# A change to a kernel

A Trainium2 kernel in raw Bass for eight cores. Each change is traced through the code before it is run; then its result is given, and at the end why.

## The inputs

From the reference program:

~~~python
kernel_name = 'mk_xattn_ffn_d2_seqx_r8_2bdd24'
~~~

The reference program's inputs, by name, type and shape, before any split over the cores:

~~~text
x: float32 [4, 256, 256]
ctx_1024: float32 [4, 256, 128]
mask_BxS2_bf1: bool [4, 256]
L0_xattn_Wq: float32 [256, 2048]
L0_xattn_Wk: float32 [128, 1024]
L0_xattn_Wv: float32 [128, 1024]
L0_xattn_Wo: float32 [2048, 256]
L0_ffn_gate_w: float32 [8, 256]
L0_ffn_w_gate: float32 [8, 256, 176]
L0_ffn_w_up: float32 [8, 256, 176]
L0_ffn_w_down: float32 [8, 176, 256]
L0_ffn_shgate_w: float32 [256]
L0_ffn_shw_gate: float32 [256, 352]
L0_ffn_shw_up: float32 [256, 352]
L0_ffn_shw_down: float32 [352, 256]
L1_xattn_in_proj_w: float32 [256, 128]
L1_xattn_conv_w: float32 [256, 1, 4]
L1_xattn_conv_b: float32 [256]
L1_xattn_x_proj_w: float32 [40, 256]
L1_xattn_dt_proj_w: float32 [256, 8]
L1_xattn_dt_proj_b: float32 [256]
L1_xattn_A_log: float32 [256, 16]
L1_xattn_D: float32 [256]
L1_ffn_gate_w: float32 [256, 768]
L1_ffn_up_w: float32 [256, 768]
L1_ffn_down_w: float32 [768, 256]
L1_ffn_gate_scale: float32 [768]
L1_ffn_up_scale: float32 [768]
L1_ffn_down_scale: float32 [256]
~~~

## The kernel

This version passes the check below. Parts that the changes do not touch are left out, as marked.

~~~python
from contextlib import ExitStack
import concourse.bass as bass
from concourse import mybir
F32 = mybir.dt.float32
BF16 = mybir.dt.bfloat16
U8 = mybir.dt.uint8
I32 = mybir.dt.int32
ALU = mybir.AluOpType
ACT = mybir.ActivationFunctionType
AX = mybir.AxisListType
P = 128
CORES = 8
B, T, D = 4, 256, 256
C = 128
HEADS, G = 16, 8
DB = D // P
ST = T // P
TB = T // P
OWN, OTHER = 0, 1
E, HE, HS = 8, 176, 352
CH = 2 * HE
CHUNKS = (E * HE + HS) // CH
CB = -(-CH // P)
CH_LAST = CH - (CB - 1) * P
DOWN_AT = 2 * DB * CH
# ... lines 26 to 29 left out
ROUND = 768
ROUNDS = 3 * PART1 // ROUND
NS, RANK, TAPS = 16, 8, 4
XP = RANK + 2 * NS
ET = 2
PAIRS = NS // 2
BC = 4
BC_TURNS = 2
EPS = 1e-5
MASKED = 1e30
LOG1P = [0.9999999705406568, -0.49999501516786626, 0.3331927134249427, -0.2484436989243044, 0.19111431080478863,
         -0.13674769705383674, 0.07836166801762622, -0.02958850739253811, 0.005253457797007794]
SMALL = [
# ... lines 43 to 46 left out
EARLY = 4
SMALL_AT = {}
SMALL_COLS = 0
# ... lines 50 to 52 left out
ROUNDS_ATT = G + 2
PAIR_IN_ROUND = (None, None, 0, 1, 2, 3, 4, 5, 6, None)
LAST_PAIR_AT_ITEM = 1
FILLS = 8
FILL_BANK = (3, 4, 5, 6, 7, 5, 6, 7)
LATE = 1
SHARED = CHUNKS - 1
CHUNK_ORDER = (SHARED, 0, 1, 2, 3)
ITEMS = [(OTHER, k) for k in CHUNK_ORDER] + [(OWN, k) for k in CHUNK_ORDER]
ITEMS_OF = [[m for m, (tb, _) in enumerate(ITEMS) if tb == block] for block in (OWN, OTHER)]
ROUND_ORDER = (4, 5, 0, 1, 2, 3)
ROUND_STEPS = [(n, step) for n in ROUND_ORDER for step in range(4)]
ROUND_AT_ITEM = (2, 2, 4, 4, 4, 3, 3, 2, 0, 0)
assert sum(ROUND_AT_ITEM) == len(ROUND_STEPS)
ROUNDER = 1.5 * 2.0 ** 20
WARM = (4, 4, 1)
Z_OTHER_AT_ITEM = 8
def build_program(nc, x, ctx_t, ctx_seq, wkv, wq, wo, ffn0, ffn1, small, mask, down_scale, bc_rows, out):
    stack = ExitStack()
    with stack:
        def sb(name, shape, dt=F32):
            return stack.enter_context(nc.sbuf_tensor(name, shape, dt))
        def sem(name):
            return stack.enter_context(nc.semaphore(name))
        sm = sb("sm", [P, SMALL_COLS])
        xs = sb("xs", [P, TB, D])
        ctx = sb("ctx", [P, T])
        seq = sb("seq", [P, T])
# ... lines 81 to 90 left out
        PR = 2
        prob = sb("prob", [P, PR, 2, TB, T])
        ot = sb("ot", [P, G, 2, T])
        s_min = sb("s_min", [P, HEADS * TB])
        s_sum = sb("s_sum", [P, HEADS * TB])
        s_inv = sb("s_inv", [P, HEADS * TB])
        kt = sb("kt", [P, G, T])
        vv = sb("vv", [P, ST, G * P])
        pt = sb("pt", [P, 2, ST, 2, T])
        qt = sb("qt", [P, 2, 2, T])
        xn = sb("xn", [P, TB, D])
        bn = sb("bn", [P, TB, 6])
        mv = sb("mv", [P, TB, 2])
        rstd = sb("rstd", [P, TB])
        neg_half = sb("neg_half", [P, TB])
        half_ident = sb("half_ident", [P, P])
        xc_th = sb("xc_th", [P, 2, ET, T])
        xc, th = xc_th[:, 0, :, :], xc_th[:, 1, :, :]
        uu = sb("uu", [P, ET, T])
        dtt = sb("dtt", [P, ET, T])
        dtu = sb("dtu", [P, ET, T])
        da = sb("da", [P, 2, 2, ET, T])
        ring = sb("ring", [P, 2, 2, ET, T])
        ypair = sb("ypair", [P, 2, ET, P])
        ys = sb("ys", [P, ET, P])
        yz = sb("yz", [P, ET, P])
        xp_rows = sb("xp_rows", [XP, T])
        b_rows = sb("b_rows", [P, BC_TURNS * BC, T])
        c_rows = sb("c_rows", [P, BC_TURNS * BC, P])
        acoef = sb("acoef", [P, ET, NS])
        dhalf = sb("dhalf", [P, ET])
        lg = sb("lg", [P, 10])
        ex = sb("ex", [P, TB, 10])
        gt, eq = sb("gt", [P, E, E]), sb("eq", [P, E, E])
        rk = sb("rk", [P, E])
        r1 = sb("r1", [P, 1])
        cm = sb("cm", [P, TB, 10])
        gcoef, ucoef = sb("gcoef", [P, J1]), sb("ucoef", [P, J1])
        largest = sb("largest", [P, 2, ROUNDS])
        nan_flag = sb("nan_flag", [P, 1])
        HID, HT = 4, 2
        hid = prob[:, :, :, :, :].rearrange("p a h t n -> p (a h t n)")[:, 0:HID * CB * P].rearrange("p (k n) -> p k n", k=HID)
        kt_flat = kt[:, :, :].rearrange("p g t -> p (g t)")
        expo, nan_part = kt_flat[:, 0:ROUND], kt_flat[:, ROUND:2 * ROUND]
        hidt = pt[:, :, :, :, :].rearrange("p a s h t -> p (a s h t)")[:, 0:HT * CB * P].rearrange("p (k b t) -> p k b t", k=HT, b=CB)
        qt_flat = qt[:, :, :, :].rearrange("p a h t -> p (a h t)")
        x_left = qt_flat[:, 0:D].rearrange("p (d t) -> p d t", d=DB)
        x_parts = [qt_flat[:, D + i * P:D + (i + 1) * P].bitcast(BF16).rearrange("p (d t) -> p d t", d=DB) for i in range(3)]
        ring_flat = ring[:, :, :, :, :].rearrange("p a n e l -> p (a n e l)")
        hid1 = ring_flat[:, 0:HID1].rearrange("p (j n) -> p j n", j=J1)
        round16 = [raw1[k].bitcast(BF16) for k in range(2)]
        bank = [stack.enter_context(nc.psum_tensor(f"bank{i}", [P, 512], F32)) for i in range(8)]
        sums = [bank[1], bank[0]]
        misc = bank[1]
        tile1 = lambda n, j, count=1: bank[2 + 2 * (j // 2) + n][:, j % 2 * P:(j % 2 + count) * P]
        kt_fill = lambda i: kt[:, 2 * i:2 * i + 2, :].rearrange("p g t -> p (g t)")
        vv_fill = lambda i: vv[:, (i - 4) // 2, (i - 4) % 2 * 512:((i - 4) % 2 + 1) * 512]
        def small_(name):
            a, b = SMALL_AT[name]
            return sm[:, a:b]
        ident, in_w, xp_w, dt_w = (small_(n) for n in ("ident", "in_w", "xp_w", "dt_w"))
        conv_w, conv_b, dt_b, d_skip = (small_(n) for n in ("conv_w", "conv_b", "dt_b", "d_skip"))
        past_flag, route_w = small_("past_flag"), small_("route_w")
        early_in, small_in, seq_in, ctx_in, x_in, wk_in, wv_in, mask_in, dsc_in, wo_in = (
            sem(n) for n in ("early_in", "small_in", "seq_in", "ctx_in", "x_in", "wk_in", "wv_in", "mask_in", "dsc_in", "wo_in"))
        wq_in = [sem(f"wq_in{i}") for i in range(4)]
        w0_in = [sem(f"w0_in{k}") for k in range(CHUNKS)]
        ffn1_in = [sem(f"ffn1_in{i}") for i in range(3)]
        rows_out, out_done = sem("rows_out"), sem("out_done")
        bc_in = [sem(f"bc_in{i}") for i in range(NS // BC)]
        a_chain, v_chain, g_chain = sem("a_chain"), sem("v_chain"), sem("g_chain")
        mv_ready, rstd_ready, xn_ready, xt_filled, xt_ready = (
            sem(n) for n in ("mv_ready", "rstd_ready", "xn_ready", "xt_filled", "xt_ready"))
        in_filled, conv_done, pre_tanh, pre_u, xp_filled, xp_ready, dt_filled, dt_read, pre_e, dt_ready, a_exp, coef_ready = (
            sem(n) for n in ("in_filled", "conv_done", "pre_tanh", "pre_u", "xp_filled", "xp_ready", "dt_filled",
                             "dt_read", "pre_e", "dt_ready", "a_exp", "coef_ready"))
        da_zero, da_ready, dbu_ready, scanned, times_c, y_init, y_added, y_done, yz_ready, yt_filled = (
            sem(n) for n in ("da_zero", "da_ready", "dbu_ready", "scanned", "times_c", "y_init", "y_added", "y_done", "yz_ready", "yt_filled"))
        fill_done, fill_copied, mbias_ready, many_ready = (sem(n) for n in ("fill_done", "fill_copied", "mbias_ready", "many_ready"))
        q_filled, q_ready = sem("q_filled"), sem("q_ready")
        s_filled, s_masked, p_exp, p_norm, t_filled, pt_ready, v_filled, ot_ready = (
            sem(n) for n in ("s_filled", "s_masked", "p_exp", "p_norm", "t_filled", "pt_ready", "v_filled", "ot_ready"))
        o_summed = [sem("o_summed_own"), sem("o_summed_other")]
        half_ready, xs_kept, y_times_z = sem("half_ready"), sem("xs_kept"), sem("y_times_z")
        lg_filled, lg_copied, eq_ready, lg_ready, lg_exp, shared_exp, pad_zero = (
            sem(n) for n in ("lg_filled", "lg_copied", "eq_ready", "lg_ready", "lg_exp", "shared_exp", "pad_zero"))
        g_filled, u_filled, h_tanh, cm_ready, h_ready, ht_filled, ht_ready, d_done = (
            sem(n) for n in ("g_filled", "u_filled", "h_tanh", "cm_ready", "h_ready", "ht_filled", "ht_ready", "d_done"))
        nan_ready = sem("nan_ready")
        z_tanh, round_step, q1_ready, x_middle, x_low, down_by_row, down_by_column = (
            sem(n) for n in ("z_tanh", "round_step", "q1_ready", "x_middle", "x_low", "down_by_row", "down_by_column"))
        g1_filled, u1_filled, h1_tanh, h1_ready, d1_done, out_ready = (
            sem(n) for n in ("g1_filled", "u1_filled", "h1_tanh", "h1_ready", "d1_done", "out_ready"))
        LN_ATT, LN_MOE_OTHER, LN_MOE_OWN, LN_Z_OTHER, LN_Z_OWN, LN_FP8 = range(6)
        XT_ATT, XT_OTHER, XT_OWN, XT_FP8 = range(4)
        side = lambda tb: 1 if tb == OTHER else 2
        BOTH = (OWN, OTHER)
        block = stack.enter_context(nc.Block())
        @block.sync
        def _(sp):
# ... lines 191 to 193 left out
            sp.dma_start(wq_sb[:, 0, :, 0:4 * P], wq[0][:, :, 0:4 * P]).then_inc(wq_in[0], 16)
            sp.dma_start(mask_sb[:, :], mask.unsqueeze(0).to_broadcast([P, T])).then_inc(mask_in, 16)
            sp.dma_start(wkv_sb[:, G * P:], wkv[:, G * P:]).then_inc(wv_in, 16)
            sp.dma_start(wq_sb[:, 0, :, 4 * P:8 * P], wq[0][:, :, 4 * P:8 * P]).then_inc(wq_in[1], 16)
            def bc_load(k):
                n, turn = slice(k * BC, (k + 1) * BC), slice(k % BC_TURNS * BC, (k % BC_TURNS + 1) * BC)
                if k >= BC_TURNS:
                    sp.wait_ge(times_c, (k - BC_TURNS + 1) * BC // 2)
                sp.dma_start(b_rows[:, turn, :], bc_rows[n, :].unsqueeze(0).to_broadcast([P, BC, T])).then_inc(bc_in[k], 16)
                sp.dma_start(c_rows[:, turn, :], bc_rows[NS + k * BC:NS + (k + 1) * BC, T - P:T].unsqueeze(0)
                             .to_broadcast([P, BC, P])).then_inc(bc_in[k], 16)
            def w0_load(k):
                sp.dma_start(w0[k][:, :], ffn0[k]).then_inc(w0_in[k], 16)
# ... lines 207 to 216 left out
            for k in (2, 0, 1):
                sp.dma_start(raw1[k], ffn1[k]).then_inc(ffn1_in[k], 16)
            sp.dma_start(dscale[:, :], down_scale.unsqueeze(0).to_broadcast([P, D])).then_inc(dsc_in, 16)
            sp.wait_ge(fill_done, FILLS)
            w0_load(CHUNK_ORDER[-1])
# ... lines 222 to 227 left out
        def _(pe):
            mm, transpose = nc.tensor.matmul, nc.tensor.transpose
            def ln_transpose(n, target, blocks):
                pe.wait_ge(xn_ready, n + 1)
                for d in range(DB):
                    for i, tb in enumerate(blocks):
                        at = (d * len(blocks) + i) * P
                        last = transpose(target[:, at:at + P], xn[:, tb, d * P:(d + 1) * P], ident)
                last.then_inc(xt_filled, 1)
            def fill(i):
                b = bank[FILL_BANK[i]]
                if FILL_BANK[i] in FILL_BANK[:i]:
                    pe.wait_ge(fill_copied, max(j for j in range(i) if FILL_BANK[j] == FILL_BANK[i]) + 1)
                if i < 4:
                    for g in (2 * i, 2 * i + 1):
                        last = mm(b[:, g % 2 * T:(g % 2 + 1) * T], wkv_sb[:, g * P:(g + 1) * P], ctx[:, :], start=True, stop=True)
                else:
                    t, half = divmod(i - 4, 2)
                    last = mm(b[:, :], ctx[:, t * P:(t + 1) * P], wkv_sb[:, G * P + half * 512:G * P + (half + 1) * 512],
                              start=True, stop=True)
                last.then_inc(fill_done, 1)
            def keep_clock(n):
                for _ in range(n):
                    mm(bank[2][:, 0:P], half_ident[:, :], half_ident[:, :], start=True, stop=True)
            def dt_rows():
                pe.wait_ge(pre_u, ET)
                pe.wait_ge(small_in, 16)
                for e in range(ET):
                    last = mm(misc[0:XP, 0:T], xp_w[:, e * XP:(e + 1) * XP], uu[:, e, :], start=e == 0, stop=e == ET - 1)
                last.then_inc(xp_filled, 1)
            def dt_steps():
                pe.wait_ge(xp_ready, 1)
                for e in range(ET):
                    last = mm(misc[:, e * T:(e + 1) * T], dt_w[0:RANK, e * P:(e + 1) * P], xp_rows[0:RANK, :], start=True, stop=True)
                last.then_inc(dt_filled, 1)
            def queries(g):
                half, at = divmod(g, G // 2)
                pe.wait_ge(wq_in[g // 2], 16)
                if g == 0:
                    pe.wait_ge(xt_ready, XT_ATT + 1)
                else:
                    pe.wait_ge(q_ready, g)
                for h in range(2):
                    w = slice((2 * at + h) * P, (2 * at + h + 1) * P)
                    for d in range(DB):
                        last = mm(bank[2][:, h * T:(h + 1) * T], wq_sb[:, half, d, w], xnt[:, d, :], start=d == 0, stop=d == DB - 1)
                last.then_inc(q_filled, 1)
            def scores(g):
                pe.wait_ge(q_ready, g + 1)
                for h in range(2):
                    if g == 0:
                        pe.wait_ge(fill_copied, h + 1)
                    else:
                        pe.wait_ge(s_masked, 2 * (g - 1) + h + 1)
                    if g in (1, 2, 3) and h == 0:
                        pe.wait_ge(fill_copied, g // 2 * 2 + 2)
                    for tb in range(TB):
                        last = mm(bank[3 + h][:, tb * T:(tb + 1) * T], qt[:, g % 2, h, tb * P:(tb + 1) * P], kt[:, g, :], start=True, stop=True)
                    last.then_inc(s_filled, 1)
            def prob_transposes(g):
                for h in range(2):
                    if g == 0:
                        pe.wait_ge(fill_copied, 6 + h)
                    else:
                        pe.wait_ge(pt_ready, 2 * (g - 1) + h + 1)
                    pe.wait_ge(p_norm, 2 * g + h + 1)
                    for s in range(ST):
                        for tb in range(TB):
                            at = (s * TB + tb) * P
                            last = transpose(bank[5 + h][:, at:at + P], prob[:, g % PR, h, tb, s * P:(s + 1) * P], ident)
                    last.then_inc(t_filled, 1)
            def values(g):
                pe.wait_ge(pt_ready, 2 * (g + 1))
                if g:
                    pe.wait_ge(ot_ready, g)
                else:
                    pe.wait_ge(fill_copied, FILLS)
                for s in range(ST):
                    last = mm(bank[7][:, :], vv[:, s, g * P:(g + 1) * P], pt[:, g % 2, s, :, :].rearrange("p h t -> p (h t)"),
                              start=s == 0, stop=s == ST - 1)
                last.then_inc(v_filled, 1)
            def outputs(g, tb):
                pe.wait_ge(ot_ready, g + 1)
                if g == 0:
                    pe.wait_ge(wo_in, 16)
                    pe.wait_ge(dt_read, ET)
                for h in range(2):
                    last = mm(sums[tb][:, 0:D], ot[:, g, h, tb * P:(tb + 1) * P], wo_sb[:, 2 * g + h, :],
                              start=g == 0 and h == 0, stop=g == G - 1 and h == 1)
                last.then_inc(o_summed[tb], 1)
# ... lines 318 to 358 left out
            def tokens_of(tb):
                ln_transpose(LN_MOE_OTHER if tb == OTHER else LN_MOE_OWN, bank[6 if tb == OTHER else 7], (tb,))
            def logits_of(tb):
                pe.wait_ge(xt_ready, 1 + side(tb))
                for d in range(DB):
                    last = mm(sums[tb][:, 0:10], xnt[:, d, tb * P:(tb + 1) * P], route_w[:, d * 10:(d + 1) * 10], start=d == 0, stop=d == DB - 1)
                last.then_inc(lg_filled, 1)
            def gate_up(m):
                tb, k = ITEMS[m]
                pe.wait_ge(w0_in[k], 16)
                if m >= 2:
                    pe.wait_ge(h_ready, m - 1)
                for n, filled in enumerate((g_filled, u_filled)):
                    for d in range(DB):
                        at = (n * DB + d) * CH
                        last = mm(bank[2 + 2 * n + m % 2][:, 0:CH], xnt[:, d, tb * P:(tb + 1) * P], w0[k][:, at:at + CH],
                                  start=d == 0, stop=d == DB - 1)
                    last.then_inc(filled, 1)
            def hid_transposes(m):
                pe.wait_ge(h_ready, m + 1)
                if m >= 2:
                    pe.wait_ge(ht_ready, m - 1)
                if m == 0:
                    pe.wait_ge(pad_zero, 1)
                for n in range(CB):
                    last = transpose(bank[6 + m % 2][:, n * P:(n + 1) * P], hid[:, m % HID, n * P:(n + 1) * P], ident)
                last.then_inc(ht_filled, 1)
            def down(m):
                tb, k = ITEMS[m]
                pe.wait_ge(ht_ready, m + 1)
                if m == ITEMS_OF[tb][0]:
                    pe.wait_ge(lg_copied, side(tb))
                for n in range(CB):
                    rows = P if n < CB - 1 else CH_LAST
                    last = mm(sums[tb][:, 0:D], hidt[0:rows, m % HT, n, :], w0[k][0:rows, DOWN_AT + n * D:DOWN_AT + (n + 1) * D],
                              start=m == ITEMS_OF[tb][0] and n == 0, stop=m == ITEMS_OF[tb][-1] and n == CB - 1)
                last.then_inc(d_done, 1)
# ... lines 396 to 399 left out
            M = len(ITEMS)
# ... lines 401 to 428 left out
            pe.wait_ge(round_step, len(ROUND_STEPS))
            def hidden_part(pair, n, i):
                if i:
                    pe.wait_ge((x_middle, x_low)[i - 1], 1)
                for j in (2 * pair, 2 * pair + 1):
                    for d in range(DB):
                        at = 2 * d * ROUND + j * P
                        last = mm(tile1(n, j), round16[n][:, at:at + P], x_parts[i][:, d, :],
                                  start=i == 0 and d == 0 and j % 2 == 0, stop=i == 2 and d == DB - 1 and j % 2 == 1)
                if i == 2:
                    last.then_inc((g1_filled, u1_filled)[n], 1)
            pe.wait_ge(xt_ready, XT_FP8 + 1)
            for pair in range(2):
                for n in range(2):
                    hidden_part(pair, n, 0)
            for pair in range(J1 // 2):
                for n in range(2):
                    for i in range(0 if pair == 2 else 1, 3):
                        hidden_part(pair, n, i)
            pe.wait_ge(down_by_row, 2)
            for j in range(J1):
# ... lines 450 to 453 left out
        def _(act):
            chain = [0]
            def link(ins):
                chain[0] += 1
                ins.then_inc(a_chain, 1)
                act.wait_ge(a_chain, chain[0])
            def copy(dst, src, scale=1.0):
                return nc.scalar.activation(dst, src, ACT.Copy, scale=scale)
# ... lines 462 to 465 left out
            def fill_copy(i):
                act.wait_ge(fill_done, i + 1)
                if i < 4:
                    copy(kt_fill(i), bank[FILL_BANK[i]][:, :]).then_inc(fill_copied, 1)
                else:
                    if i == 4:
                        act.wait_ge(many_ready, 1)
                    copy(vv_fill(i), bank[FILL_BANK[i]][:, :], scale=mask_any[:, 0:1]).then_inc(fill_copied, 1)
            def q_copy(g):
                act.wait_ge(q_filled, g + 1)
                if g >= 2:
                    act.wait_ge(s_filled, 2 * (g - 1))
                copy(qt[:, g % 2, :, :].rearrange("p h t -> p (h t)"), bank[2][:, :]).then_inc(q_ready, 1)
            def softplus_parts():
                act.wait_ge(dt_filled, 1)
                for e in range(ET):
                    last = nc.scalar.activation(th[:, e, :], misc[:, e * T:(e + 1) * T], ACT.Abs, bias=dt_b[:, e:e + 1])
                link(last)
                nc.scalar.activation(dtt[:, :, :], th[:, :, :], ACT.Exp, scale=-1.0).then_inc(pre_e, 1)
                for e in range(ET):
                    nc.scalar.activation(xc[:, e, :], misc[:, e * T:(e + 1) * T], ACT.Relu, bias=dt_b[:, e:e + 1]).then_inc(dt_read, 1)
            def own_inputs():
                act.wait_ge(coef_ready, 1)
                for e in range(ET):
                    nc.scalar.activation(ys[:, e, :], uu[:, e, T - P:T], ACT.Copy, scale=dhalf[:, e:e + 1]).then_inc(y_init, 1)
            def decay(p, i):
                v = 2 * p + i
                if p == 0 and i == 0:
                    act.wait_ge(dt_ready, 1)
                    act.wait_ge(da_zero, 1)
                if p >= 2 and i == 0:
                    act.wait_ge(scanned, p - 1)
                for e in range(ET):
                    nc.scalar.activation(da[:, p % 2, i, e, 1:T], dtt[:, e, 1:T], ACT.Exp, scale=acoef[:, e, v:v + 1]).then_inc(da_ready, 1)
            def prob_exp(g, h):
                act.wait_ge(s_masked, 2 * g + h + 1)
                for tb in range(TB):
                    i = (2 * g + h) * TB + tb
                    p = prob[:, g % PR, h, tb, :]
                    last = nc.scalar.activation(p, p, ACT.Exp, bias=s_min[:, i:i + 1], scale=-1.0, accum_out=s_sum[:, i:i + 1])
                last.then_inc(p_exp, 1)
            def pt_copy(g):
                for h in range(2):
                    act.wait_ge(t_filled, 2 * g + h + 1)
                    if g >= 2 and h == 0:
                        act.wait_ge(v_filled, g - 1)
                    copy(pt[:, g % 2, :, h, :], bank[5 + h][:, :].rearrange("p (s t) -> p s t", s=ST)).then_inc(pt_ready, 1)
            def ot_copy(g):
                act.wait_ge(v_filled, g + 1)
                copy(ot[:, g, :, :].rearrange("p h t -> p (h t)"), bank[7][:, :]).then_inc(ot_ready, 1)
# ... lines 516 to 527 left out
            for r in range(ROUNDS_ATT):
                pair = PAIR_IN_ROUND[r + 1] if r + 1 < ROUNDS_ATT else PAIRS - 1
                if r < G:
                    prob_exp(r, 0)
# ... lines 532 to 541 left out
                if r == 0:
# ... lines 543 to 545 left out
                    own_inputs()
                if pair is not None:
                    decay(pair, 0)
                if r >= 2:
                    ot_copy(r - 2)
                if pair is not None:
                    decay(pair, 1)
                if 1 <= r <= G:
                    pt_copy(r - 1)
            def tokens_copy(tb):
                act.wait_ge(xt_filled, (XT_OTHER if tb == OTHER else XT_OWN) + 1)
                copy(xnt[:, :, tb * P:(tb + 1) * P], bank[6 if tb == OTHER else 7][:, 0:D].rearrange("p (d t) -> p d t", d=DB)).then_inc(xt_ready, 1)
            def logits_exp(tb):
                act.wait_ge(lg_filled, side(tb))
                nc.scalar.activation(ex[:, tb, E:E + 1], sums[tb][:, E:E + 1], ACT.Exp, scale=-1.0).then_inc(shared_exp, 1)
            def gate_exp(tb):
                act.wait_ge(lg_ready, side(tb))
                nc.scalar.activation(ex[:, tb, 0:E], lg[:, 0:E], ACT.Exp).then_inc(lg_exp, 1)
            def hid_tanh(m):
                act.wait_ge(g_filled, m + 1)
                if m == 0:
                    act.wait_ge(pad_zero, 1)
                if m >= HID:
                    act.wait_ge(ht_filled, m - HID + 1)
                nc.scalar.activation(hid[:, m % HID, 0:CH], bank[2 + m % 2][:, 0:CH], ACT.Tanh, scale=0.5).then_inc(h_tanh, 1)
            def hid_copy(m):
                act.wait_ge(ht_filled, m + 1)
                if m >= HT:
                    act.wait_ge(d_done, m - HT + 1)
                copy(hidt[:, m % HT, :, :].rearrange("p b t -> p (b t)"), bank[6 + m % 2][:, 0:CB * P]).then_inc(ht_ready, 1)
            def z_gate(tb, n):
                act.wait_ge(xn_ready, n + 1)
                nc.scalar.activation(yz[:, tb, :], xn[:, tb, 0:P], ACT.Tanh, scale=0.5).then_inc(z_tanh, 1)
            def scale_rows(half):
                act.wait_ge(down_by_column, half + 1)
                for j in range(half * J1 // 2, (half + 1) * J1 // 2):
                    w = raw1[2][:, j * D:(j + 1) * D]
                    last = nc.scalar.activation(w, w, ACT.Identity, scale=ucoef[:, j:j + 1])
                last.then_inc(down_by_row, 1)
# ... lines 585 to 610 left out
        def _(dve):
            v_ = nc.vector
            chain = [0]
            def link(ins):
                chain[0] += 1
                ins.then_inc(v_chain, 1)
                dve.wait_ge(v_chain, chain[0])
            def statistics(n, blocks, source=None):
                for tb in blocks:
                    last = v_.bn_stats(bn[:, tb, :], xs[:, tb, :] if source is None else source)
                link(last)
                for tb in blocks:
                    last = v_.bn_aggr(mv[:, tb, :], bn[:, tb, :])
                link(last)
                at = slice(blocks[0], blocks[-1] + 1)
                v_.tensor_scalar(rstd[:, at].unsqueeze(2), mv[:, at, 1:2], EPS, None, ALU.add).then_inc(mv_ready, 1)
            def normalise(n, blocks, columns=D):
                dve.wait_ge(rstd_ready, n + 1)
                for tb in blocks:
                    last = v_.tensor_scalar(xn[:, tb, 0:columns], xs[:, tb, 0:columns], mv[:, tb, 0:1], rstd[:, tb:tb + 1], ALU.subtract, ALU.mult)
                last.then_inc(xn_ready, 1)
            def conv(e):
                dve.wait_ge(in_filled, 1)
                w = conv_w[:, e * TAPS:(e + 1) * TAPS]
                i = misc[:, e * T:(e + 1) * T]
                link(v_.tensor_scalar(xc[:, e, :], i, w[:, TAPS - 1:TAPS], conv_b[:, e:e + 1], ALU.mult, ALU.add))
                for back in range(1, TAPS):
                    o = xc[:, e, back:T]
                    last = v_.scalar_tensor_tensor(o, i[:, 0:T - back], w[:, TAPS - 1 - back:TAPS - back], o, ALU.mult, ALU.add)
                    if back < TAPS - 1:
                        link(last)
                last.then_inc(conv_done, 1)
            def gated_inputs(e):
                dve.wait_ge(pre_tanh, e + 1)
                v_.scalar_tensor_tensor(uu[:, e, :], th[:, e, :], 1.0, xc[:, e, :], ALU.add, ALU.mult).then_inc(pre_u, 1)
            def coefficients():
                dve.wait_ge(a_exp, 1)
                v_.tensor_scalar(acoef[:, :, :], acoef[:, :, :], -1.0, None, ALU.mult)
                v_.tensor_scalar(gcoef[:, :], small_("g_scale"), -0.5, None, ALU.mult)
                v_.scalar_tensor_tensor(ucoef[:, :], small_("g_scale"), -0.5, small_("u_scale"), ALU.mult, ALU.mult)
                v_.tensor_scalar(half_ident[:, :], ident, 0.5, None, ALU.mult).then_inc(half_ready, 1)
                v_.tensor_scalar(dhalf[:, :], d_skip, 0.5, None, ALU.mult).then_inc(coef_ready, 1)
            def mask_parts():
                dve.wait_ge(mask_in, 16)
                v_.reduce_max(mask_any[:, :], mask_sb[:, :], AX.X).then_inc(many_ready, 1)
                v_.tensor_scalar(mask_bias[:, :], mask_sb[:, :], 1.0, MASKED, ALU.subtract, ALU.mult).then_inc(mbias_ready, 1)
            SOFTPLUS_AT = (0, 3, 6, len(LOG1P))
            def softplus(part):
                if part == 0:
                    dve.wait_ge(pre_e, 1)
                for c in LOG1P[::-1][SOFTPLUS_AT[part]:SOFTPLUS_AT[part + 1]]:
                    if c == LOG1P[-1]:
                        link(v_.tensor_scalar(dtu[:, :, :], dtt[:, :, :], c, None, ALU.mult))
                    else:
                        link(v_.scalar_tensor_tensor(dtu[:, :, :], dtu[:, :, :], c, dtt[:, :, :], ALU.add, ALU.mult))
            def steps_of_time():
                dve.wait_ge(dt_read, ET)
                link(v_.tensor_tensor(dtt[:, :, :], dtu[:, :, :], xc[:, :, :], ALU.add))
                v_.scalar_tensor_tensor(dtu[:, :, 0:T - P], dtt[:, :, 0:T - P], past_flag, uu[:, :, 0:T - P], ALU.mult, ALU.mult)
                v_.tensor_tensor(dtu[:, :, T - P:T], dtt[:, :, T - P:T], uu[:, :, T - P:T], ALU.mult).then_inc(dt_ready, 1)
            def times_b(p):
                if p == 0:
                    dve.wait_ge(dt_ready, 1)
                if 2 * p % BC == 0:
                    dve.wait_ge(bc_in[2 * p // BC], 32)
                if p >= 2:
                    dve.wait_ge(times_c, p - 1)
                if p >= 3:
                    dve.wait_ge(y_added, p - 2)
                at = 2 * p % (BC_TURNS * BC)
                v_.tensor_tensor(ring[:, p % 2, :, :, :], dtu[:, :, :].unsqueeze(1).to_broadcast([P, 2, ET, T]),
                                 b_rows[:, at:at + 2, :].unsqueeze(2).to_broadcast([P, 2, ET, T]), ALU.mult).then_inc(dbu_ready, 1)
            def scan(p):
                chained = ring[:, p % 2, :, :, :].rearrange("p n e l -> p (n e l)")
                dve.wait_ge(da_ready, 2 * ET * (p + 1))
                dve.wait_ge(dbu_ready, p + 1)
                v_.tensor_tensor_scan(chained, da[:, p % 2, :, :, :].rearrange("p n e l -> p (n e l)"), chained, 0.0,
                                      ALU.mult, ALU.add).then_inc(scanned, 1)
            def multiply_c(p):
                dve.wait_ge(scanned, p + 1)
                own = ring[:, p % 2, :, :, T - P:T]
                at = 2 * p % (BC_TURNS * BC)
                v_.tensor_tensor(own if p else ypair[:, :, :, :], own, c_rows[:, at:at + 2, :].unsqueeze(2).to_broadcast([P, 2, ET, P]),
                                 ALU.mult).then_inc(times_c, 1)
            def add_y(p):
                dve.wait_ge(times_c, p + 1)
                if p >= 2:
                    dve.wait_ge(y_added, p - 1)
                v_.tensor_tensor(ypair[:, :, :, :], ypair[:, :, :, :], ring[:, p % 2, :, :, T - P:T], ALU.add).then_inc(y_added, 1)
            def sum_y():
                dve.wait_ge(y_init, ET)
                dve.wait_ge(y_added, PAIRS - 1)
                link(v_.tensor_tensor(ys[:, :, :], ys[:, :, :], ypair[:, 0, :, :], ALU.add))
                v_.tensor_tensor(ys[:, :, :], ys[:, :, :], ypair[:, 1, :, :], ALU.add).then_inc(y_done, 1)
            def mask_scores(g):
                if g == 0:
                    dve.wait_ge(mbias_ready, 1)
                for h in range(2):
                    if g >= PR:
                        dve.wait_ge(t_filled, 2 * (g - PR) + h + 1)
                    dve.wait_ge(s_filled, 2 * g + h + 1)
                    for tb in range(TB):
                        i = (2 * g + h) * TB + tb
                        last = v_.tensor_tensor_reduce(
                            out=prob[:, g % PR, h, tb, :], in0=bank[3 + h][:, tb * T:(tb + 1) * T], in1=mask_bias[:, :],
                            scale=-(float(P) ** -0.5), scalar=3.0e38, op0=ALU.add, op1=ALU.min, accum_out=s_min[:, i:i + 1])
                    last.then_inc(s_masked, 1)
            def normalise_scores(g):
                i = 2 * TB * g
                dve.wait_ge(p_exp, 2 * (g + 1))
                link(v_.reciprocal(s_inv[:, i:i + 2 * TB], s_sum[:, i:i + 2 * TB]))
                for h in range(2):
                    for tb in range(TB):
                        n = i + h * TB + tb
                        p = prob[:, g % PR, h, tb, :]
                        last = v_.tensor_scalar(p, p, s_inv[:, n:n + 1], None, ALU.mult)
                    last.then_inc(p_norm, 1)
            def rounding(i):
                n, step = ROUND_STEPS[i]
                k, at = divmod(n * ROUND, PART1)
                w = raw1[k][:, at:at + ROUND]
                if step == 0:
                    dve.wait_ge(ffn1_in[k], 16)
                if i:
                    dve.wait_ge(round_step, i)
                if step == 0:
                    last = v_.tensor_scalar(expo.bitcast(I32), w.bitcast(I32), 0x7F800000, None, ALU.bitwise_and)
                elif step == 1:
                    last = v_.tensor_scalar(expo, expo, 2.0 ** -6, ROUNDER, ALU.max, ALU.mult)
                elif step == 2:
                    last = v_.tensor_tensor_reduce(out=w, in0=w, in1=expo, scale=1.0, scalar=0.0, op0=ALU.add, op1=ALU.max,
                                                   accum_out=largest[:, 0, n:n + 1])
                else:
                    rounded = round16[k][:, 2 * at:2 * at + ROUND] if k < 2 else w
                    last = v_.tensor_tensor_reduce(out=rounded, in0=expo, in1=w, scale=1.0, scalar=0.0, op0=ALU.subtract, op1=ALU.max,
                                                   accum_out=largest[:, 1, n:n + 1])
                last.then_inc(round_step, 1)
            def overflow_flag():
                dve.wait_ge(round_step, len(ROUND_STEPS))
                both = largest[:, :, 0:2 * PART1 // ROUND]
                link(v_.tensor_scalar(both[:, 0, :], both[:, 0, :], 256.0 * ROUNDER, None, ALU.subtract))
                link(v_.tensor_tensor(both[:, 0, :], both[:, 0, :], both[:, 1, :], ALU.max))
                link(v_.reduce_max(nan_flag[:, :], both[:, 0, :], AX.X))
                v_.tensor_scalar(nan_flag[:, :], nan_flag[:, :], 7.3e35, 0.0, ALU.mult, ALU.mult).then_inc(nan_ready, 1)
            def heads_sum(tb, n):
                dve.wait_ge(o_summed[tb], G)
                link(v_.tensor_tensor(xs[:, tb, :], xs[:, tb, :], sums[tb][:, 0:D], ALU.add))
                statistics(n, (tb,))
            dve.wait_ge(x_in, 16)
            statistics(LN_ATT, BOTH)
            mask_parts()
            normalise(LN_ATT, BOTH)
            dve.wait_ge(early_in, 16)
            conv(0)
            conv(1)
            gated_inputs(0)
            gated_inputs(1)
            for r in range(ROUNDS_ATT):
                pair = PAIR_IN_ROUND[r]
                if r < G:
                    mask_scores(r)
                if r == 0:
                    coefficients()
                    normalise_scores(0)
                    softplus(0)
                if r == 1:
                    softplus(1)
                    normalise_scores(1)
                    softplus(2)
                    steps_of_time()
                    times_b(0)
                if pair is not None:
                    scan(pair)
                if 2 <= r < G:
                    normalise_scores(r)
                if pair is not None:
                    if pair + 1 < PAIRS:
                        times_b(pair + 1)
                    multiply_c(pair)
                    if pair:
                        add_y(pair)
            heads_sum(OTHER, LN_MOE_OTHER)
            normalise(LN_MOE_OTHER, (OTHER,))
            heads_sum(OWN, LN_MOE_OWN)
            normalise(LN_MOE_OWN, (OWN,))
            def shared_gate(tb):
                dve.wait_ge(shared_exp, side(tb))
                e = ex[:, tb, E:E + 1]
                link(v_.tensor_scalar(e, e, 1.0, None, ALU.add))
                link(v_.reciprocal(e, e))
                v_.tensor_scalar(cm[:, tb, E:E + 1], e, 0.5, None, ALU.mult).then_inc(cm_ready, 1)
            def gates(tb):
                dve.wait_ge(lg_filled, side(tb))
                last = v_.tensor_copy(lg[:, :], sums[tb][:, 0:10])
                last.then_inc(lg_copied, 1)
                dve.wait_ge(lg_copied, side(tb))
                logits = lg[:, 0:E]
                a = logits.unsqueeze(1).to_broadcast([P, E, E])
                c = logits.unsqueeze(2).to_broadcast([P, E, E])
                v_.tensor_tensor(gt[:, :, :], a, c, ALU.is_gt)
                v_.tensor_tensor(eq[:, :, :], a, c, ALU.is_equal)
                link(v_.reduce_max(r1[:, :], logits, AX.X))
                eq_flat = eq[:, :, :].rearrange("p e j -> p (e j)")
                v_.tensor_tensor(eq_flat, eq_flat, small_("lower"), ALU.mult).then_inc(eq_ready, 1)
                v_.tensor_scalar(logits, logits, r1[:, 0:1], None, ALU.subtract).then_inc(lg_ready, 1)
                dve.wait_ge(eq_ready, side(tb))
                link(v_.tensor_tensor(gt[:, :, :], gt[:, :, :], eq[:, :, :], ALU.add))
                link(v_.reduce_sum(rk[:, :], gt[:, :, :], AX.X))
                link(v_.tensor_scalar(rk[:, :], rk[:, :], 1.5, None, ALU.is_lt))
                dve.wait_ge(lg_exp, side(tb))
                weights = ex[:, tb, 0:E]
                link(v_.tensor_tensor(weights, weights, rk[:, :], ALU.mult))
                link(v_.reduce_sum(r1[:, :], weights, AX.X))
                link(v_.reciprocal(r1[:, :], r1[:, :]))
                v_.tensor_scalar(cm[:, tb, 0:E], weights, r1[:, 0:1], 0.5, ALU.mult, ALU.mult).then_inc(cm_ready, 1)
            def hidden(m):
                tb, k = ITEMS[m]
                dve.wait_ge(h_tanh, m + 1)
                h = hid[:, m % HID, 0:CH]
                link(v_.scalar_tensor_tensor(h, h, 1.0, bank[2 + m % 2][:, 0:CH], ALU.add, ALU.mult))
                dve.wait_ge(u_filled, m + 1)
                dve.wait_ge(cm_ready, 2 * side(tb) - (k == SHARED))
                for e, lo, hi in [(2 * k, 0, HE), (2 * k + 1, HE, CH)] if k != SHARED else [(E, 0, CH)]:
                    last = v_.scalar_tensor_tensor(hid[:, m % HID, lo:hi], bank[4 + m % 2][:, lo:hi], cm[:, tb, e:e + 1],
                                                   hid[:, m % HID, lo:hi], ALU.mult, ALU.mult)
                last.then_inc(h_ready, 1)
            def keep_residual(n, source):
                statistics(n, (OWN,), source)
                v_.tensor_copy(xs[:, OWN, :], source).then_inc(xs_kept, 1)
                dve.wait_ge(xs_kept, 1 if n == LN_Z_OWN else 2)
            def residual(tb, n):
                dve.wait_ge(d_done, ITEMS_OF[tb][-1] + 1)
                if tb == OTHER:
                    link(v_.tensor_tensor(xs[:, tb, :], xs[:, tb, :], sums[tb][:, 0:D], ALU.add))
                    statistics(n, (tb,))
                else:
                    keep_residual(n, sums[OWN][:, 0:D])
            def multiply_y(tb):
                dve.wait_ge(y_done, 1)
                dve.wait_ge(xn_ready, (LN_Z_OTHER if tb == OTHER else LN_Z_OWN) + 1)
                v_.tensor_tensor(ys[:, tb, :], ys[:, tb, :], xn[:, tb, 0:P], ALU.mult).then_inc(y_times_z, 1)
            def gate_y(tb):
                g = yz[:, tb, :]
                dve.wait_ge(y_times_z, side(tb))
                dve.wait_ge(z_tanh, side(tb))
                v_.scalar_tensor_tensor(g, g, 1.0, ys[:, tb, :], ALU.add, ALU.mult).then_inc(yz_ready, 1)
            shared_gate(OTHER)
            gates(OTHER)
            for m in range(len(ITEMS)):
                hidden(m)
                if m == 2:
                    shared_gate(OWN)
                    gates(OWN)
                if m == LAST_PAIR_AT_ITEM:
                    scan(PAIRS - 1)
                    multiply_c(PAIRS - 1)
                    add_y(PAIRS - 1)
                    sum_y()
                for i in range(ROUND_AT_ITEM[m]):
                    rounding(sum(ROUND_AT_ITEM[:m]) + i)
                if m == Z_OTHER_AT_ITEM - 1:
                    overflow_flag()
                    residual(OTHER, LN_Z_OTHER)
                if m == Z_OTHER_AT_ITEM:
                    normalise(LN_Z_OTHER, (OTHER,), P)
                    multiply_y(OTHER)
                    gate_y(OTHER)
            residual(OWN, LN_Z_OWN)
            normalise(LN_Z_OWN, (OWN,), P)
            multiply_y(OWN)
            gate_y(OWN)
            dve.wait_ge(yt_filled, 1)
            keep_residual(LN_FP8, bank[0][:, 0:D])
            normalise(LN_FP8, (OWN,))
            dve.wait_ge(xt_ready, XT_FP8 + 1)
            link(v_.tensor_tensor(x_left, misc[:, 0:D].rearrange("p (d t) -> p d t", d=DB), x_parts[0], ALU.subtract))
            v_.tensor_copy(x_parts[1], x_left).then_inc(x_middle, 1)
            dve.wait_ge(x_middle, 1)
            v_.tensor_tensor(x_parts[2], x_left, x_parts[1], ALU.subtract).then_inc(x_low, 1)
            for j in range(0, J1, 2):
                dve.wait_ge(h1_tanh, j + 2)
                both = hid1[:, j:j + 2, :].rearrange("p j t -> p (j t)")
                link(v_.scalar_tensor_tensor(both, both, 1.0, tile1(0, j, 2), ALU.add, ALU.mult))
                dve.wait_ge(u1_filled, j // 2 + 1)
                v_.tensor_tensor(both, both, tile1(1, j, 2), ALU.mult).then_inc(h1_ready, 1)
# ... lines 896 to 898 left out
        def _(pool):
            gp = nc.gpsimd
            chain = [0]
            def link(ins):
                chain[0] += 1
                ins.then_inc(g_chain, 1)
                pool.wait_ge(g_chain, chain[0])
            link(gp.memset(neg_half[:, :], -0.5))
            gp.memset(da[:, :, :, :, 0:1], 0.0).then_inc(da_zero, 1)
            def inverse_root(n, first, last):
                pool.wait_ge(mv_ready, n + 1)
                r = rstd[:, first:last + 1]
                gp.tensor_tensor(r, r, neg_half[:, first:last + 1], ALU.pow).then_inc(rstd_ready, 1)
            def overflow(n):
                k, at = divmod(n * ROUND, PART1)
                w = raw1[k][:, at:at + ROUND]
                pool.wait_ge(round_step, ROUND_STEPS.index((n, 3)) + 1)
                if n != ROUND_ORDER[0]:
                    pool.wait_ge(q1_ready, ROUND_ORDER.index(n))
                link(gp.tensor_scalar(nan_part, w, 7.3e35, 0.0, ALU.mult, ALU.mult))
                gp.tensor_tensor(w, nan_part, w, ALU.add).then_inc(q1_ready, 1)
            def scale_down(half):
                if half == 0:
                    pool.wait_ge(dsc_in, 16)
                    pool.wait_ge(q1_ready, 2)
                w = raw1[2][:, half * PART1 // 2:(half + 1) * PART1 // 2].rearrange("p (j d) -> p j d", d=D)
                gp.tensor_tensor(w, w, dscale[:, :].unsqueeze(1).to_broadcast([P, J1 // 2, D]), ALU.mult).then_inc(down_by_column, 1)
            inverse_root(LN_ATT, OWN, OTHER)
            pool.wait_ge(t_filled, HEADS)
            gp.memset(hid[:, :, CH:CB * P], 0.0).then_inc(pad_zero, 1)
            inverse_root(LN_MOE_OTHER, OTHER, OTHER)
            inverse_root(LN_MOE_OWN, OWN, OWN)
            overflow(ROUND_ORDER[0])
            overflow(ROUND_ORDER[1])
            scale_down(0)
            scale_down(1)
            inverse_root(LN_Z_OTHER, OTHER, OTHER)
            inverse_root(LN_Z_OWN, OWN, OWN)
            inverse_root(LN_FP8, OWN, OWN)
def kernel(x, ctx_1024, mask_BxS2_bf1, L0_xattn_Wq, L0_xattn_Wk, L0_xattn_Wv, L0_xattn_Wo, L0_ffn_gate_w, L0_ffn_w_gate,
           L0_ffn_w_up, L0_ffn_w_down, L0_ffn_shgate_w, L0_ffn_shw_gate, L0_ffn_shw_up, L0_ffn_shw_down,
           L1_xattn_in_proj_w, L1_xattn_conv_w, L1_xattn_conv_b, L1_xattn_x_proj_w, L1_xattn_dt_proj_w,
           L1_xattn_dt_proj_b, L1_xattn_A_log, L1_xattn_D, L1_ffn_gate_w, L1_ffn_up_w, L1_ffn_down_w,
           L1_ffn_gate_scale, L1_ffn_up_scale, L1_ffn_down_scale):
    import concourse.bacc as bacc
    import numpy as np
    from concourse.bass_utils import run_bass_kernel_spmd
    f32 = np.float32
    def blocks(w):
        n = w.shape[0] // P
        return w.reshape(n, P, -1).transpose(1, 0, 2).reshape(P, -1)
    def swapped(w, half, axis):
        return np.roll(np.asarray(w), -P * half, axis=axis)
    wkv = np.concatenate([np.asarray(L0_xattn_Wk), np.asarray(L0_xattn_Wv)], axis=1)
    gate = np.concatenate([np.asarray(L0_ffn_w_gate).transpose(1, 0, 2).reshape(D, E * HE), np.asarray(L0_ffn_shw_gate)], axis=1)
    up = np.concatenate([np.asarray(L0_ffn_w_up).transpose(1, 0, 2).reshape(D, E * HE), np.asarray(L0_ffn_shw_up)], axis=1)
    down = np.concatenate([np.asarray(L0_ffn_w_down).reshape(E * HE, D), np.asarray(L0_ffn_shw_down)])
    down = np.concatenate([down.reshape(CHUNKS, CH, D), np.zeros((CHUNKS, CB * P - CH, D), f32)], axis=1)
    cut = lambda w: w.reshape(DB, P, CHUNKS, CH).transpose(2, 1, 0, 3).reshape(CHUNKS, P, DB * CH)
# ... lines 958 to 960 left out
    route[:, E] = np.asarray(L0_ffn_shgate_w)
    lower = np.broadcast_to((np.arange(E)[None, :] < np.arange(E)[:, None]).astype(f32).reshape(1, E * E), (P, E * E))
    xp_scale = np.full((P, 1), 0.5, f32)
    xp_scale[RANK:RANK + NS] = 0.25
    def weights(half):
        own = lambda w, axis=0: swapped(w, half, axis)
        dt_w[:RANK] = own(L1_xattn_dt_proj_w).T
        parts = {
            "ident": np.eye(P, dtype=f32), "in_w": own(L1_xattn_in_proj_w).T, "xp_w": blocks(own(np.asarray(L1_xattn_x_proj_w).T)), "dt_w": dt_w,
            "a_log": blocks(own(L1_xattn_A_log)), "conv_w": blocks(own(np.asarray(L1_xattn_conv_w).reshape(ET * P, TAPS))),
            "conv_b": blocks(own(L1_xattn_conv_b)[:, None]), "dt_b": blocks(own(L1_xattn_dt_proj_b)[:, None]),
            "d_skip": blocks(own(L1_xattn_D)[:, None]), "g_scale": blocks(np.asarray(L1_ffn_gate_scale)[:, None]),
            "u_scale": blocks(np.asarray(L1_ffn_up_scale)[:, None]), "route_w": blocks(own(route)), "lower": lower, "xp_scale": xp_scale,
            "past_flag": np.full((P, 1), half, f32),
        }
# ... lines 976 to 988 left out
    for core in range(CORES):
        b, half = divmod(core, 2)
        past = ctx[b, 0:P] if half else np.zeros((P, C), f32)
        tokens = swapped(swapped(xa[b], half, 0), half, 1).reshape(TB, P, D).transpose(1, 0, 2)
        mine = by_half[half]
        arrays = {
# ... lines 995 to 999 left out
    args = [nc.dram_tensor(name, a.shape, mybir.dt.from_np(a.dtype), kind="ExternalInput").ap() for name, a in given[0].items()]
    out = nc.dram_tensor("out", (P, D), F32, kind="ExternalOutput").ap()
    bc_rows = nc.dram_tensor("bc_rows", (2 * NS, T), F32, kind="Internal").ap()
# ... lines 1003 to 1006 left out
~~~

## The check

Each version is built for the chip and then run in the instruction-level simulator with its race detector on. The run must end, and the outputs must be finite and agree with the reference within bounds. A version can fail by a data race, a semaphore race, a deadlock, NaN or inf, wrong values, a read of memory that it has not written, or a refusal by the build. The simulator fills memory that was never written with NaN and refuses most reads of bytes that still belong to an earlier tile.

## Change 1, to the kernel above

~~~diff
--- before.py
+++ after.py
@@ -159,6 +159,7 @@
         rows_out, out_done = sem("rows_out"), sem("out_done")
         bc_in = [sem(f"bc_in{i}") for i in range(NS // BC)]
         a_chain, v_chain, g_chain = sem("a_chain"), sem("v_chain"), sem("g_chain")
+        inv_ready = sem("inv_ready")
         mv_ready, rstd_ready, xn_ready, xt_filled, xt_ready = (
             sem(n) for n in ("mv_ready", "rstd_ready", "xn_ready", "xt_filled", "xt_ready"))
         in_filled, conv_done, pre_tanh, pre_u, xp_filled, xp_ready, dt_filled, dt_read, pre_e, dt_ready, a_exp, coef_ready = (
@@ -668,18 +669,6 @@
                 link(v_.tensor_tensor(dtt[:, :, :], dtu[:, :, :], xc[:, :, :], ALU.add))
                 v_.scalar_tensor_tensor(dtu[:, :, 0:T - P], dtt[:, :, 0:T - P], past_flag, uu[:, :, 0:T - P], ALU.mult, ALU.mult)
                 v_.tensor_tensor(dtu[:, :, T - P:T], dtt[:, :, T - P:T], uu[:, :, T - P:T], ALU.mult).then_inc(dt_ready, 1)
-            def times_b(p):
-                if p == 0:
-                    dve.wait_ge(dt_ready, 1)
-                if 2 * p % BC == 0:
-                    dve.wait_ge(bc_in[2 * p // BC], 32)
-                if p >= 2:
-                    dve.wait_ge(times_c, p - 1)
-                if p >= 3:
-                    dve.wait_ge(y_added, p - 2)
-                at = 2 * p % (BC_TURNS * BC)
-                v_.tensor_tensor(ring[:, p % 2, :, :, :], dtu[:, :, :].unsqueeze(1).to_broadcast([P, 2, ET, T]),
-                                 b_rows[:, at:at + 2, :].unsqueeze(2).to_broadcast([P, 2, ET, T]), ALU.mult).then_inc(dbu_ready, 1)
             def scan(p):
                 chained = ring[:, p % 2, :, :, :].rearrange("p n e l -> p (n e l)")
                 dve.wait_ge(da_ready, 2 * ET * (p + 1))
@@ -692,11 +681,6 @@
                 at = 2 * p % (BC_TURNS * BC)
                 v_.tensor_tensor(own if p else ypair[:, :, :, :], own, c_rows[:, at:at + 2, :].unsqueeze(2).to_broadcast([P, 2, ET, P]),
                                  ALU.mult).then_inc(times_c, 1)
-            def add_y(p):
-                dve.wait_ge(times_c, p + 1)
-                if p >= 2:
-                    dve.wait_ge(y_added, p - 1)
-                v_.tensor_tensor(ypair[:, :, :, :], ypair[:, :, :, :], ring[:, p % 2, :, :, T - P:T], ALU.add).then_inc(y_added, 1)
             def sum_y():
                 dve.wait_ge(y_init, ET)
                 dve.wait_ge(y_added, PAIRS - 1)
@@ -715,16 +699,10 @@
                             out=prob[:, g % PR, h, tb, :], in0=bank[3 + h][:, tb * T:(tb + 1) * T], in1=mask_bias[:, :],
                             scale=-(float(P) ** -0.5), scalar=3.0e38, op0=ALU.add, op1=ALU.min, accum_out=s_min[:, i:i + 1])
                     last.then_inc(s_masked, 1)
-            def normalise_scores(g):
+            def invert_sums(g):
                 i = 2 * TB * g
                 dve.wait_ge(p_exp, 2 * (g + 1))
-                link(v_.reciprocal(s_inv[:, i:i + 2 * TB], s_sum[:, i:i + 2 * TB]))
-                for h in range(2):
-                    for tb in range(TB):
-                        n = i + h * TB + tb
-                        p = prob[:, g % PR, h, tb, :]
-                        last = v_.tensor_scalar(p, p, s_inv[:, n:n + 1], None, ALU.mult)
-                    last.then_inc(p_norm, 1)
+                v_.reciprocal(s_inv[:, i:i + 2 * TB], s_sum[:, i:i + 2 * TB]).then_inc(inv_ready, 1)
             def rounding(i):
                 n, step = ROUND_STEPS[i]
                 k, at = divmod(n * ROUND, PART1)
@@ -771,24 +749,19 @@
                     mask_scores(r)
                 if r == 0:
                     coefficients()
-                    normalise_scores(0)
+                    invert_sums(0)
                     softplus(0)
                 if r == 1:
                     softplus(1)
-                    normalise_scores(1)
+                    invert_sums(1)
                     softplus(2)
                     steps_of_time()
-                    times_b(0)
                 if pair is not None:
                     scan(pair)
                 if 2 <= r < G:
-                    normalise_scores(r)
+                    invert_sums(r)
                 if pair is not None:
-                    if pair + 1 < PAIRS:
-                        times_b(pair + 1)
                     multiply_c(pair)
-                    if pair:
-                        add_y(pair)
             heads_sum(OTHER, LN_MOE_OTHER)
             normalise(LN_MOE_OTHER, (OTHER,))
             heads_sum(OWN, LN_MOE_OWN)
@@ -864,7 +837,7 @@
                 if m == LAST_PAIR_AT_ITEM:
                     scan(PAIRS - 1)
                     multiply_c(PAIRS - 1)
-                    add_y(PAIRS - 1)
+                if m == LAST_PAIR_AT_ITEM + 1:
                     sum_y()
                 for i in range(ROUND_AT_ITEM[m]):
                     rounding(sum(ROUND_AT_ITEM[:m]) + i)
@@ -923,7 +896,39 @@
                     pool.wait_ge(q1_ready, 2)
                 w = raw1[2][:, half * PART1 // 2:(half + 1) * PART1 // 2].rearrange("p (j d) -> p j d", d=D)
                 gp.tensor_tensor(w, w, dscale[:, :].unsqueeze(1).to_broadcast([P, J1 // 2, D]), ALU.mult).then_inc(down_by_column, 1)
+            def times_b(p):
+                if p == 0:
+                    pool.wait_ge(dt_ready, 1)
+                if 2 * p % BC == 0:
+                    pool.wait_ge(bc_in[2 * p // BC], 32)
+                if p >= 2:
+                    pool.wait_ge(times_c, p - 1)
+                if p >= 3:
+                    pool.wait_ge(y_added, p - 2)
+                at = 2 * p % (BC_TURNS * BC)
+                gp.tensor_tensor(ring[:, p % 2, :, :, :], dtu[:, :, :].unsqueeze(1).to_broadcast([P, 2, ET, T]),
+                                 b_rows[:, at:at + 2, :].unsqueeze(2).to_broadcast([P, 2, ET, T]), ALU.mult).then_inc(dbu_ready, 1)
+            def add_y(p):
+                pool.wait_ge(times_c, p + 1)
+                if p >= 2:
+                    pool.wait_ge(y_added, p - 1)
+                gp.tensor_tensor(ypair[:, :, :, :], ypair[:, :, :, :], ring[:, p % 2, :, :, T - P:T], ALU.add).then_inc(y_added, 1)
+            def normalise_scores(g):
+                i = 2 * TB * g
+                pool.wait_ge(inv_ready, g + 1)
+                p = prob[:, g % PR, :, :, :].rearrange("p h t n -> p (h t) n")
+                gp.tensor_tensor(p, p, s_inv[:, i:i + 2 * TB].unsqueeze(2).to_broadcast([P, 2 * TB, T]), ALU.mult).then_inc(p_norm, 2)
             inverse_root(LN_ATT, OWN, OTHER)
+            for r in range(G + 1):
+                if r < G:
+                    normalise_scores(r)
+                if r >= 2:
+                    add_pair = PAIR_IN_ROUND[r]
+                    if add_pair:
+                        add_y(add_pair)
+                if 1 <= r:
+                    times_b(r - 1)
+            add_y(PAIRS - 1)
             pool.wait_ge(t_filled, HEADS)
             gp.memset(hid[:, :, CH:CB * P], 0.0).then_inc(pad_zero, 1)
             inverse_root(LN_MOE_OTHER, OTHER, OTHER)
~~~

### Trace

1. Diff hunks in order.
 - A new semaphore `inv_ready`.
 - `times_b` leaves the Vector block. It writes `ring[:, p % 2]`, reads `dtu` and `b_rows`, and increments `dbu_ready`.
 - `add_y` leaves the Vector block. It updates `ypair`, reads `ring`, and increments `y_added`.
 - `normalise_scores` becomes `invert_sums` on Vector: one reciprocal into `s_inv`, incrementing `inv_ready`.
 - The Vector round loop calls `invert_sums` and drops `times_b` and `add_y`.
 - In the item loop `add_y(PAIRS - 1)` goes, and `sum_y()` moves from item 1 to item 2.
 - The Pool block gains `times_b`, `add_y`, `normalise_scores` (one multiply over `prob[:, g % PR]`, `then_inc(p_norm, 2)`), a loop over r = 0..8, and then `add_y(PAIRS - 1)`. All of this sits between `inverse_root(LN_ATT, OWN, OTHER)` and `pool.wait_ge(t_filled, HEADS)`.

2. Operands on Pool. `ring`, `dtu`, `b_rows`, `ypair`, `prob` and `s_inv` all come from `sb(...)`, so they are SBUF. The Trainium skill's PSUM page bars GpSimd from PSUM, and no new operand lies there. Shapes: `times_b` has [128, 2, 2, 256] on all three operands. `normalise_scores` has p as [128, 4, 256] against `s_inv` [128, 4] broadcast to [128, 4, 256]. In `prob` the h and t dimensions are adjacent, so "(h t)" merges. The s_inv column order i + h*TB + tb matches that merge. Legal and correctly indexed.

3. Is `prob` ordered? ACT's `prob_exp(g, h)` increments `p_exp`. Vector waits `p_exp` 2(g+1), then increments `inv_ready`. Pool waits `inv_ready` g+1, so it sees both the exponentials and `s_inv`. PE waits `p_norm` 2g+h+1. The count jumps from 2g to 2g+2, which satisfies h = 0 and h = 1 together, and the one instruction covers both heads. The next writer of the slot, `mask_scores(g + 2)`, waits `t_filled` 2g+h+1, which follows the transposes. Ordered.

4. The increment of 2: the skill's key constraints say compute semaphores increment by 1. Whether the builder refuses 2 on a compute instruction is not shown by the printed lines. It stays a small risk of a build refusal.

5. The `ring` slots. Pool r=1 runs `times_b(0)` after `dt_ready` 1 and `bc_in[0]` 32. r=2 runs `times_b(1)`. r=3 runs `add_y(1)`, then `times_b(2)`, which waits `times_c` 1, so `multiply_c(0)` has finished with slot 0. r=4 runs `add_y(2)`, then `times_b(3)`, which waits `times_c` 2 and `y_added` 1; that wait covers `add_y(1)`'s read of slot 1. At r=8, `times_b(7)` waits `times_c` 6 and `y_added` 5, again covering slot 1. The skill's GpSimd page warns that consecutive Pool instructions do not order the cores; here the `y_added` waits are real waits. No race.

6. `b_rows` refill. `bc_load(2)` waits `times_c` 2. `multiply_c(1)` follows `scan(1)`, which waits `dbu_ready` 2, so `times_b(0)` and `times_b(1)` have completed on Pool. The removed Vector wait on `bc_in` also protected the `c_rows` read. Now `dbu_ready` carries it, since Pool waited for 32 before its multiply. Covered.

7. `ypair`. `multiply_c(0)` writes it. `add_y(1)` waits `times_c` 2, after that write. Each later `add_y(p)` waits `y_added` p-1. `sum_y` waits `y_added` 7, the full count. Data order holds.

8. Do the attention rounds progress? Vector round 2: `scan(0)` needs `dbu_ready` 1, given at Pool r=1. Its `invert_sums(2)` comes after that scan and releases Pool's `normalise_scores(2)`. Pool then issues `times_b(1)`, needed by round 3's `scan(1)`. Middle trip: Pool r=5 runs `normalise_scores(5)`, `add_y(3)` (waits `times_c` 4, from Vector round 5), then `times_b(4)`, which round 6's `scan(4)` needs. Last trip: Pool r=8 has no normalise. `add_y(6)` waits `times_c` 7, from round 8, then `times_b(7)` runs. `PAIR_IN_ROUND[2]` is 0, hence falsy, so no `add_y(0)` is issued. No cycle up to here.

9. After the loop Pool issues `add_y(7)`, which begins with `pool.wait_ge(times_c, 8)`. Who gives the eighth increment? `PAIR_IN_ROUND` holds pairs 0..6 only, so the Vector round loop ends with `times_c` = 7. The eighth is `multiply_c(PAIRS - 1)` under `if m == LAST_PAIR_AT_ITEM:`, inside the item loop at m = 1.

10. What must Vector pass before m = 1? Directly after the round loop come `heads_sum(OTHER, LN_MOE_OTHER)` and `normalise(LN_MOE_OTHER, (OTHER,))`. LN_MOE_OTHER is 1, so the latter executes `dve.wait_ge(rstd_ready, 2)`. `rstd_ready` is incremented only in Pool's `inverse_root`. The first call, for LN_ATT, gives 1. The second, `inverse_root(LN_MOE_OTHER, OTHER, OTHER)`, is after `add_y(PAIRS - 1)` in Pool's stream.

11. The cycle: Pool waits for `times_c` 8; that increment is later in Vector's stream than its wait for `rstd_ready` 2; that increment is later in Pool's stream than its wait. Could the sequencer skip a wait? No. Each engine has one program counter, and the skill lists only TensorE's early LDWEIGHTS as a reorder. `times_c` has no other producer in the printed lines. The left-out parts likely give no extra increment.

12. A second cycle stands behind it: `hid_tanh(0)` waits `pad_zero` 1, whose memset also follows `add_y(7)`, while `hidden(0)` waits `h_tanh` 1 before m = 1 is reached. Moving `sum_y` to item 2 does not help, because `add_y(7)` blocks Pool long before.

13. Weighing: the data hand-overs of the moved work close. The increment by 2 could draw a refusal, but it is only possible. The cycle of step 11 occurs on every schedule, on every core, straight after the attention rounds. The forecast is a deadlock: Pool held at `times_c` 8 and Vector at `rstd_ready` 2.

Verdict before the run: it deadlocks (chance of passing: 2 in 100).

### Result

The version deadlocked.

~~~text
DeadlockException: Deadlock detected!
simulate(): machine quiescent with 55 timeline(s) still parked — deadlock:
  core 0 I-1181: parked on SemWait { wait: SyncWait { sync_type: semaphore, id: 133, ant_name: Some("rstd_ready"), wait_mode: sem_ge_imm, wait_value: Some(2), wait_reg: None }, receive_overhead_ns: 7 }
  core 0 I-1521: parked on SemWait { wait: SyncWait { sync_type: semaphore, id: 153, ant_name: Some("times_c"), wait_mode: sem_ge_imm, wait_value: Some(8), wait_reg: None }, receive_overhead_ns: 8 }
  core 0 I-412: parked on SemWait { wait: SyncWait { sync_type: semaphore, id: 134, ant_name: Some("xn_ready"), wait_mode: sem_ge_imm, wait_value: Some(2), wait_reg: None }, receive_overhead_ns: 29 }
[cut]
~~~

## Trying a fix

Steps 9 to 11 found it: Vector's `rstd_ready` 2 and Pool's `times_c` 8 are the parked waits, and `xn_ready` 2 is downstream. Pool must issue the pad memset and both LN_MOE roots before `add_y(PAIRS - 1)`, yet run it before the later rounding work; the message is cut.

~~~diff
--- before.py
+++ after.py
@@ -929,9 +929,9 @@
                 if 1 <= r:
                     times_b(r - 1)
-            add_y(PAIRS - 1)
             pool.wait_ge(t_filled, HEADS)
             gp.memset(hid[:, :, CH:CB * P], 0.0).then_inc(pad_zero, 1)
             inverse_root(LN_MOE_OTHER, OTHER, OTHER)
             inverse_root(LN_MOE_OWN, OWN, OWN)
+            add_y(PAIRS - 1)
             overflow(ROUND_ORDER[0])
             overflow(ROUND_ORDER[1])
~~~

Pool now gives `pad_zero` 1 and `rstd_ready` 3 before waiting for `times_c` 8, so Vector reaches item 1 and supplies it. Item 2's `sum_y()` then gets `y_added` 7, with no `overflow` ahead of it. The add still finishes before `y_done` releases later work. The remaining risk is an ordering fault in the moved multiplies that the deadlock hid; the printed hand-overs close, so a pass is likely. Chance of passing: 87 in 100.

The patched version passed the check.

The run confirms that the deadlock is gone with all the moved work still on Pool; the patched version was not run on a chip. The patch cures the fault and gives up no overlap: `overflow(ROUND_ORDER[0])` needs `round_step` 4, which Vector gives only after `multiply_c(PAIRS - 1)`. "before the later rounding work" binds only from `overflow(ROUND_ORDER[1])` on: its `round_step` 8 comes after `sum_y()` in item 2.

## Why change 1 failed

Each engine's stream stops at an unmet wait, so a producer placed behind it cannot run until that wait is met; the rule comes from the code and the message. In the original kernel Vector issued `add_y(PAIRS - 1)` right after the eighth `multiply_c`, so Pool never waited on that semaphore. The Trainium skill's page on hangs lists unsatisfiable semaphore waits as a cause, so a chip would hang too (not run).

The trace in hindsight. Steps 9 to 11 decided it and hold. Step 1 has a slip that changes nothing: the three function definitions stand before `inverse_root(LN_ATT, OWN, OTHER)`, and only the loop and the last `add_y` call stand after it. Step 12's second cycle through `pad_zero` is also real by the code; the patched version does not have it, since its memset now precedes `add_y(PAIRS - 1)`. Step 4's doubt is settled for the check: the patched version keeps `then_inc(p_norm, 2)` and builds. Step 11's remark on left-out lines was a guess, and the message bears out that no eighth increment arrived.

To carry over. When work moves to another engine's in-order stream, find for each of its waits the instruction that gives the count waited for, and check that the engine which issues that instruction can reach it without needing anything placed behind the wait, above all for a last item peeled off the loop.
